# A change to a kernel

A Trainium2 kernel in raw Bass. Each change is traced through the code before it is run; then its result is given, and at the end why.

## The inputs

From the reference program:

~~~python
kernel_name = 'mk_conv_preact_d1_conv_nhwc512_r2_c3d0ce'
_drawn_inputs = setup_inputs
def setup_inputs(seed: int=0):
    np.random.seed(seed)
    _w = jnp.asarray
    def _rec_inputs():
        import jax
        import jax.numpy as jnp
        _gk = jax.random.key(seed)
        x = -0.0003957 + 1 * jax.random.normal(jax.random.fold_in(_gk, 1), (8, 56, 56, 256), jnp.float32)
        return x
    x = _rec_inputs()
    def _L0_conv_setup():
        import jax, jax.numpy as jnp
        import numpy as np
        DIM = 256
        HEADS = 8
        HEAD_DIM = DIM // HEADS
        N_WIN = 7
        TOPK = 4
        SCALE = DIM ** (-0.5)
        def _grid2seq(t, rs):
            B, C, H, W = t.shape
            rh, rw = (H // rs[0], W // rs[1])
            t = t.reshape(B, HEADS, HEAD_DIM, rh, rs[0], rw, rs[1])
            t = t.transpose(0, 1, 3, 5, 4, 6, 2)
            return (t.reshape(B, HEADS, rh * rw, rs[0] * rs[1], HEAD_DIM), rh, rw)
        def _seq2grid(t, rh, rw, rs):
            B, m, nreg, _, d = t.shape
            t = t.reshape(B, m, rh, rw, rs[0], rs[1], d)
            t = t.transpose(0, 1, 6, 2, 4, 3, 5)
            return t.reshape(B, m * d, rh * rs[0], rw * rs[1])
        key = jax.random.key(seed)
        ks = jax.random.split(key, 7)
        B, H, W = (8, 56, 56)
        x = jax.random.normal(ks[0], (B, H, W, DIM), dtype=jnp.float32)
        qkv_w = jax.random.normal(ks[1], (3 * DIM, DIM), dtype=jnp.float32) * DIM ** (-0.5)
        qkv_b = jnp.zeros((3 * DIM,), dtype=jnp.float32)
        lepe_w = jax.random.normal(ks[2], (DIM, 1, 3, 3), dtype=jnp.float32) * 0.1
        lepe_b = jnp.zeros((DIM,), dtype=jnp.float32)
        out_w = jax.random.normal(ks[3], (DIM, DIM), dtype=jnp.float32) * DIM ** (-0.5)
        out_b = jnp.zeros((DIM,), dtype=jnp.float32)
        return {'x': x, 'qkv_w': qkv_w, 'qkv_b': qkv_b, 'lepe_w': lepe_w, 'lepe_b': lepe_b, 'out_w': out_w, 'out_b': out_b}
    _L0_conv_all = _L0_conv_setup()
    _L0_conv_in = {k: v for k, v in _L0_conv_all.items() if k in ('qkv_w', 'qkv_b', 'lepe_w', 'lepe_b', 'out_w', 'out_b')}
    del _L0_conv_all
    return {'x': x, 'L0_conv_qkv_w': _L0_conv_in['qkv_w'], 'L0_conv_qkv_b': _L0_conv_in['qkv_b'], 'L0_conv_lepe_w': _L0_conv_in['lepe_w'], 'L0_conv_lepe_b': _L0_conv_in['lepe_b'], 'L0_conv_out_w': _L0_conv_in['out_w'], 'L0_conv_out_b': _L0_conv_in['out_b']}
def setup_inputs(seed=0):
    import zlib
    import numpy as np
    out = dict(_drawn_inputs(seed))
    spreads = {'L0_conv_qkv_b': (0.0, 0.1), 'L0_conv_lepe_b': (0.0, 0.1), 'L0_conv_out_b': (0.0, 0.1)}
    factors = {}
    for name, (base, spread) in spreads.items():
        noise = np.random.default_rng([zlib.crc32(name.encode()), seed]).standard_normal(out[name].shape)
        drawn = base * np.exp(spread * noise) if base else spread * noise
        out[name] = jnp.asarray(drawn.astype(out[name].dtype))
    for name, factor in factors.items():
        out[name] = (out[name] * factor).astype(out[name].dtype)
    return out
~~~

## The kernel

This version passes the check below. Lines that stand in the diff are not repeated here, as marked.

~~~python
from contextlib import ExitStack
import concourse.bass as bass
# ... lines 3 to 8 stand in the diff
P = 128
NB, H, W, C = 8, 56, 56, 256
HEADS, HD = 8, 32
NWIN, TOPK = 7, 4
RS = H // NWIN
RT = RS * RS
NREG = NWIN * NWIN
ROW = RS * W
TOK = H * W
KC = C // P
HG = P // HD
PAIRS = HEADS // 2
KEYS = TOPK * RT
CH = KEYS // P
TT = 2 * W
NT = ROW // TT
PADW = W + 2
GROUP = C // 32
# ... lines 27 to 32 stand in the diff
    x_img = x.rearrange("(b r) (j p) c -> b p (r j) c", b=NB, p=TT)
    with ExitStack() as ctx:
        def sb(name, shape, dt=F32):
            return ctx.enter_context(nc.sbuf_tensor(name, shape, dt))
        def sem(name):
            return ctx.enter_context(nc.semaphore(name))
        wqkv = sb("wqkv", [P, KC, 3 * C])
        wout = sb("wout", [P, KC, C])
        bqkv = sb("bqkv", [P, 3 * KC])
        bq_scaled = sb("bq_scaled", [P, KC])
        bout = sb("bout", [TT, C])
        taps = sb("taps", [P, KC, TAPS])
        btap = sb("btap", [P, KC])
        ident = sb("ident", [P, P])
        group = sb("group", [P, P])
        x_tok = sb("x_tok", [P, NWIN * NT * C])
        x_in = x_tok[0:TT, :].rearrange("p (t c) -> p t c", c=C)
        v_pad = x_tok[:, 0:KC * PADW * PADW].rearrange("p (k r c) -> p k r c", k=KC, r=PADW)
        xn = sb("xn", [P, KC, TOK])
        k_all = sb("k_all", [P, KC, TOK])
        v_tok = sb("v_tok", [RT, NREG, C])
        lepe = sb("lepe", [P, KC, TOK])
        q_blocks = sb("q_blocks", [P, KC, NWIN, HG, RT])
        o_row = sb("o_row", [P, KC, ROW])
        resid = sb("resid", [TT, NT, C])
        o_stage = sb("o_stage", [TT, NT, C])
        probs = sb("probs", [P, PAIRS, KEYS])
        v_row = probs[:, :, :].rearrange("p a b -> p (a b)")[:, 0:KC * ROW].rearrange("p (k t) -> p k t", k=KC)
        probs_t = sb("probs_t", [P, CH, HEADS * RT])
        k_sel = sb("k_sel", [P, 2, KC, KEYS])
        v_sel = sb("v_sel", [P, 2, CH, C])
        neg_max = sb("neg_max", [P, PAIRS])
        denom = sb("denom", [P, PAIRS])
        rdenom = sb("rdenom", [P, PAIRS])
        stats = sb("stats", [P, KC, NWIN, 6])
        mv = sb("mv", [P, KC, 2])
        dev = sb("dev", [P, KC])
        var2 = sb("var2", [P, KC])
        rstd = sb("rstd", [P, KC])
        neg_half = sb("neg_half", [P, KC])
        shift = sb("shift", [P, KC])
        x_sum = sb("x_sum", [P, KC, NREG])
        qk_mean = sb("qk_mean", [P, 2 * KC, NREG])
# ... lines 76 to 84 stand in the diff
        setup_done, zeros_done = sem("setup_done"), sem("zeros_done")
        x_turned, x_evac, stats_done, mean_done, mean_taken, var_done = map(
            sem, ("x_turned", "x_evac", "stats_done", "mean_done", "mean_taken", "var_done"))
        var_ready, scale_ready, row_normed, region_sums = map(sem, ("var_ready", "scale_ready", "row_normed", "region_sums"))
        var_eps, rstd_ready = sem("var_eps"), sem("rstd_ready")
        v_proj, k_proj, v_evac, k_evac, v_turned, v_tok_evac, pad_clear, pad_evac = map(
            sem, ("v_proj", "k_proj", "v_evac", "k_evac", "v_turned", "v_tok_evac", "pad_clear", "pad_evac"))
        means_proj, means_evac, affinity_done, top_done, lepe_done = map(
            sem, ("means_proj", "means_evac", "affinity_done", "top_done", "lepe_done"))
        q_proj, q_evac_act, q_evac_dve = sem("q_proj"), sem("q_evac_act"), sem("q_evac_dve")
        k_sel_done, scores_done, max_done, exp_done, probs_done = map(
            sem, ("k_sel_done", "scores_done", "max_done", "exp_done", "probs_done"))
        probs_turned, probs_t_evac, attn_done, o_row_done, out_proj, out_evac, resid_ready = map(
            sem, ("probs_turned", "probs_t_evac", "attn_done", "o_row_done", "out_proj", "out_evac", "resid_ready"))
        def by_region(flat):
            return flat.rearrange("p (g r c) -> p r g c", g=NWIN, r=RS)
        def by_image(flat):
            return flat.rearrange("p (r g c) -> p r g c", r=RS, g=NWIN)
        def q_block(s, k, h):
# ... lines 104 to 110 stand in the diff
        block = ctx.enter_context(nc.Block())
        @block.sync
        def _(sp):
            sp.dma_start(x_in, x_img[0]).then_inc(x_in_done, 16)
            sp.dma_start(ident[:], ident_d).then_inc(weights_in, 16)
            sp.dma_start(group[:], group_d).then_inc(weights_in, 16)
            sp.dma_start(wqkv[:], w_qkv.rearrange("(k p) o -> p k o", p=P)).then_inc(weights_in, 16)
            sp.dma_start(bqkv[:], b_qkv).then_inc(weights_in, 16)
            sp.dma_start(taps[:], w_tap).then_inc(weights_in, 16)
# ... lines 120 to 147 stand in the diff
                    sp.dma_start(x_in, x_img[b + 1]).then_inc(x_in_done, 16)
                with sp.Fori(1, NWIN) as rr:
                    store_row(b * NWIN + rr - 1)
                    regions(b, rr)
                store_row(b * NWIN + NWIN - 1)
# ... lines 153 to 159 stand in the diff
            pool.memset(q_blocks[:, :, :, :, :], 0.0).then_inc(zeros_done, 1)
            def add_bias(g):
                pool.wait_ge(resid_in, 16 * (g + 1))
                pool.tensor_tensor(resid[:], resid[:], bout[:, :].unsqueeze(1).to_broadcast([TT, NT, C]),
                                   ALU.add).then_inc(resid_ready, 1)
            def regions(b, rr):
# ... lines 166 to 180 stand in the diff
                pool.wait_ge(var_eps, b + 1)
                pool.tensor_tensor(rstd[:], var2[:], neg_half[:], ALU.pow).then_inc(rstd_ready, 1)
                wait_alone(pool, x_turned, KC * NWIN * (b + 1))
# ... lines 184 to 230 stand in the diff
                        n = KC * t + k
                        act.wait_ge(x_turned, KC * NWIN * b + n + 1)
                        act.copy(xn[:, k, ROW * t:ROW * (t + 1)], bank[n % 4][:, 0:ROW]).then_inc(x_evac, 1)
                act.wait_ge(scale_ready, b + 1)
                with act.Fori(0, NWIN) as rr:
                    g = b * NWIN + rr
# ... lines 237 to 244 stand in the diff
                                       bias=bqkv[:, 2 * KC + k:2 * KC + k + 1]).then_inc(v_evac, 1)
                    for k in range(KC):
                        act.wait_ge(k_proj, KC * g + k + 1)
# ... lines 248 to 254 stand in the diff
                act.wait_ge(means_proj, b + 1)
# ... lines 256 to 263 stand in the diff
            def settle(ins, base):
                own[0] += 1
                ins.then_inc(dve_self, 1)
                wait_alone(dve, dve_self, base + own[0])
            dve.wait_ge(weights_in, 16 * N_WEIGHTS)
# ... lines 269 to 276 stand in the diff
                for t in range(TAPS):
                    for k in range(KC):
                        src = v_pad[:, k, bass.ds(rr * RS + t // 3, RS), t % 3:t % 3 + W]
                        if t == 0:
                            ins = dve.tensor_scalar(o[k], src, taps[:, k, 0:1], btap[:, k:k + 1], ALU.mult, ALU.add)
                        else:
                            dve.wait_ge(dve_self, base + KC * (t - 1) + k + 1)
                            ins = dve.scalar_tensor_tensor(o[k], src, taps[:, k, t:t + 1], o[k], ALU.mult, ALU.add)
                        if t < TAPS - 1:
                            ins.then_inc(dve_self, 1)
                        elif k == KC - 1:
                            ins.then_inc(lepe_done, 1)
            def sums_row(b, rr):
                dve.wait_ge(row_normed, KC * (b * NWIN + rr + 1))
                for k in range(KC):
                    ins = dve.tensor_reduce(
# ... lines 293 to 351 stand in the diff
                own[0] = 0
                base = b * PER_IMAGE
                for k in range(KC):
                    last = dve.bn_aggr(mv[:, k, :], stats[:, k, :, :])
                last.then_inc(mean_done, 1)
                dve.wait_ge(mean_taken, b + 1)
                settle(dve.tensor_tensor(dev[:], mv[:, :, 0], bank[4][:, 0:KC], ALU.subtract), base)
                settle(dve.tensor_tensor(dev[:], dev[:], dev[:], ALU.mult), base)
                dve.tensor_tensor(var2[:], dev[:], mv[:, :, 1], ALU.add).then_inc(var_done, 1)
                dve.wait_ge(var_ready, b + 1)
                dve.tensor_scalar(var2[:], bank[5][:, 0:KC], EPS, None, ALU.add).then_inc(var_eps, 1)
                dve.wait_ge(rstd_ready, b + 1)
                dve.scalar_tensor_tensor(shift[:], bank[4][:, 0:KC], -1.0, rstd[:], ALU.mult,
                                         ALU.mult).then_inc(scale_ready, 1)
                sums_row(b, 0)
# ... lines 367 to 384 stand in the diff
            pe.wait_ge(zeros_done, 2)
            def project(dst, col, rr, done):
                for k in range(KC):
# ... lines 388 to 454 stand in the diff
                        last.then_inc(x_turned, 1)
                pe.wait_ge(mean_done, b + 1)
                pe.matmul(bank[4][:, 0:KC], group[:], mv[:, :, 0], start=True, stop=True).then_inc(mean_taken, 1)
# ... lines 458 to 475 stand in the diff
                            last = pe.transpose(bank[4 + reg // 2][0:RT, at:at + P],
                                                v_row[:, k, RT * reg:RT * (reg + 1)], ident[:])
# ... lines 478 to 499 stand in the diff
    from concourse.bass_utils import run_bass_kernel_spmd as run
    def chunked(a):
        a = np.asarray(a)
        return np.ascontiguousarray(np.moveaxis(a.reshape(-1, P, *a.shape[1:]), 0, 1))
    arrays = {
        "x": np.ascontiguousarray(np.asarray(x).reshape(NB * NWIN, ROW, C)),
        "w_qkv": np.ascontiguousarray(np.asarray(L0_conv_qkv_w).T),
        "w_out": np.ascontiguousarray(np.asarray(L0_conv_out_w).T),
        "b_qkv": chunked(L0_conv_qkv_b),
        "b_out": np.ascontiguousarray(np.broadcast_to(np.asarray(L0_conv_out_b), (TT, C))),
        "w_tap": chunked(np.asarray(L0_conv_lepe_w).reshape(C, TAPS)),
        "b_tap": chunked(L0_conv_lepe_b),
        "ident": np.eye(P, dtype=np.float32),
        "group": np.kron(np.eye(P // GROUP), np.full((GROUP, GROUP), 1.0 / GROUP)).astype(np.float32),
    }
    nc = bacc.Bacc("TRN2", target_bir_lowering=False, num_devices=1)
    args = [nc.dram_tensor(f"{n}_dram", list(a.shape), F32, kind="ExternalInput").ap() for n, a in arrays.items()]
    out = nc.dram_tensor("out_dram", [NB * NWIN, ROW, C], F32, kind="ExternalOutput").ap()
    attention_kernel(nc, *args, out)
    r = run(nc, [{f"{n}_dram": a for n, a in arrays.items()}], core_ids=[0])
    return r.results[0]["out_dram"].reshape(NB, H, W, C)
~~~

## The check

Each version is built for the chip and then run in the instruction-level simulator with its race detector on. The run must end, and the outputs must be finite and agree with the reference within bounds. A version can fail by a data race, a semaphore race, a deadlock, NaN or inf, wrong values, a read of memory that it has not written, or a refusal by the build. The simulator fills memory that was never written with NaN and refuses most reads of bytes that still belong to an earlier tile. The race detector takes semaphore waits and drains, with what follows from them, as order. Queue order serves between TensorE's matmuls and transposes, except in the row-tile case below; on another engine it does not order a compute instruction's write after an earlier compute instruction's read, whatever the distance. It also counts as data races, when nothing orders them, two engines on one PSUM bank and 32-partition quadrant, reads included; two matmuls from different row tiles of one tiling mode into one bank and quadrant; and two Pool instructions in which different Q7 cores both read or both write the same 16 partitions, the cores being counted from each operand's start partition. A wait on an engine's compute instruction covers its earlier compute instructions. Most reads of SBUF or PSUM bytes last written under another tensor's name are refused, padding included.

## Change 1, to the kernel above

~~~diff
--- before.py
+++ after.py
@@ -3,6 +3,7 @@
 from concourse import mybir
 F32 = mybir.dt.float32
 U32 = mybir.dt.uint32
+I32 = mybir.dt.int32
 ALU = mybir.AluOpType
 ACT = mybir.ActivationFunctionType
 AX = mybir.AxisListType
@@ -27,6 +28,9 @@
 EPS = 1e-5
 SCALE = C ** -0.5
 TAPS = 9
+IDX_BITS = 6
+BY_DMA = 3
+START = 1
 def attention_kernel(nc, x, w_qkv, w_out, b_qkv, b_out, w_tap, b_tap, ident_d, group_d, out):
     x_rows = x.rearrange("g (j p) c -> g p j c", p=TT)
     out_rows = out.rearrange("g (j p) c -> g p j c", p=TT)
@@ -76,9 +80,11 @@
         affinity = sb("affinity", [NREG, NREG])
         top = sb("top", [NREG, 8])
         top_idx = sb("top_idx", [NREG, 8], U32)
-        idx_row = sb("idx_row", [1, NREG * TOPK], U32)
+        packed_idx = sb("packed_idx", [NREG, TOPK], I32)
+        idx_row = sb("idx_row", [1, NREG], I32)
         bank = [ctx.enter_context(nc.psum_tensor(f"bank{i}", [P, 512], F32)) for i in range(8)]
         weights_in, x_in_done, idx_in = sem("weights_in"), sem("x_in_done"), sem("idx_in")
+        v_sel_done = sem("v_sel_done")
         v_sel_in = [sem("v_sel_in0"), sem("v_sel_in1")]
         resid_in, out_stored = sem("resid_in"), sem("out_stored")
         dve_self = sem("dve_self")
@@ -104,7 +110,13 @@
             return q_blocks[s, k, :, h, :].rearrange("p g (r c) -> p r g c", r=RS)
         def slot_uses(g, rc):
             return g * (4 if rc % 2 == 0 else 3) + rc // 2 + 1
+        q_bank = [bank[7], bank[3]]
         N_WEIGHTS = 8
+        def chosen(eng, rr, rc):
+            word = eng.value_load(idx_row[0:1, bass.ds(rr * NWIN + rc, 1)])
+            return [nc.s_assert_within((word >> (IDX_BITS * j)) & (2 ** IDX_BITS - 1), 0, NREG - 1,
+                                       skip_runtime_bounds_check_because="max_index gives one of the 49 regions")
+                    for j in range(TOPK)]
         def wait_alone(eng, semaphore, value):
             eng.wait_ge(semaphore, value)
             eng.wait_ge(weights_in, 16 * N_WEIGHTS)
@@ -120,28 +132,28 @@
             sp.dma_start(btap[:], b_tap).then_inc(weights_in, 16)
             sp.dma_start(wout[:], w_out.rearrange("(k p) o -> p k o", p=P)).then_inc(weights_in, 16)
             sp.dma_start(bout[:], b_out).then_inc(weights_in, 16)
+            sp.sem_inc(out_stored, START)
             def store_row(g):
-                sp.wait_ge(out_evac, 2 * g + 2)
+                sp.wait_ge(out_evac, START + 2 * g + 2)
                 sp.dma_start(out_rows[g], o_stage[:]).then_inc(out_stored, 16)
             def regions(b, rr):
                 g = b * NWIN + rr
                 for rc in range(NWIN):
                     r = g * NWIN + rc
-                    wait_alone(sp, attn_done, r - 1 if rc else r)
-                    for j in range(TOPK):
-                        reg = sp.value_load(idx_row[0:1, bass.ds((rr * NWIN + rc) * TOPK + j, 1)],
-                                            min_val=0, max_val=NREG - 1)
+                    reg = chosen(sp, rr, rc)
+                    wait_alone(sp, attn_done, START + (r - 1 if rc else r))
+                    for j in range(BY_DMA):
                         half = RT * (j % 2)
                         sp.dma_start(v_sel[half:half + RT, rc % 2, j // 2, :],
-                                     v_tok[:, bass.ds(reg, 1), :]).then_inc(v_sel_in[rc % 2], 16)
+                                     v_tok[:, bass.ds(reg[j], 1), :]).then_inc(v_sel_in[rc % 2], 16)
                     if rc == 2:
-                        sp.wait_ge(out_evac, 2 * g)
+                        sp.wait_ge(out_evac, START + 2 * g)
                         sp.dma_start(resid[:], x_rows[g]).then_inc(resid_in, 16)
             def image(b, last):
                 sp.wait_ge(top_done, b + 1)
-                sp.dma_start(idx_row[:], top_idx[:, 0:TOPK]).then_inc(idx_in, 16)
+                sp.dma_start(idx_row[:], packed_idx[:, 0:1]).then_inc(idx_in, 16)
                 wait_alone(sp, idx_in, 16 * (b + 1))
-                wait_alone(sp, v_tok_evac, 4 * NWIN * (b + 1))
+                wait_alone(sp, v_tok_evac, START + 4 * NWIN * (b + 1))
                 regions(b, 0)
                 if not last:
                     sp.wait_ge(lepe_done, NWIN * (b + 1))
@@ -153,7 +165,7 @@
             with sp.Fori(0, NB - 1) as b:
                 image(b, False)
             image(NB - 1, True)
-            sp.wait_ge(out_stored, 16 * NB * NWIN)
+            sp.wait_ge(out_stored, START + 16 * NB * NWIN)
         @block.gpsimd
         def _(pool):
             pool.memset(neg_half[:], -0.5).then_inc(zeros_done, 1)
@@ -166,15 +178,20 @@
                 g = b * NWIN + rr
                 for rc in range(NWIN):
                     r = g * NWIN + rc
-                    pool.wait_ge(scores_done, PAIRS * (r - 1) if rc else PAIRS * r)
+                    reg = chosen(pool, rr, rc)
+                    pool.wait_ge(scores_done, START + PAIRS * (r - 1 if rc else r))
                     for j in range(TOPK):
-                        reg = pool.value_load(idx_row[0:1, bass.ds((rr * NWIN + rc) * TOPK + j, 1)],
-                                              min_val=0, max_val=NREG - 1)
                         last = pool.tensor_copy(k_sel[:, rc % 2, :, RT * j:RT * (j + 1)],
-                                                k_all[:, :, bass.ds(reg * RT, RT)])
+                                                k_all[:, :, bass.ds(reg[j] * RT, RT)])
                     last.then_inc(k_sel_done, 1)
+                    pool.wait_ge(attn_done, START + (r - 1 if rc else r))
+                    pool.tensor_copy(v_sel[RT:2 * RT, rc % 2, 1, :],
+                                     v_tok[:, bass.ds(reg[BY_DMA], 1), :].rearrange("p n c -> p (n c)")
+                                     ).then_inc(v_sel_done, 1)
                     if rc == 4:
                         add_bias(g)
+            for s in (pad_evac,):
+                pool.sem_inc(s, START)
             pool.wait_ge(weights_in, 16 * N_WEIGHTS)
             with pool.Fori(0, NB) as b:
                 pool.wait_ge(zeros_done, 2)
@@ -184,47 +201,56 @@
                 pool.memset(v_pad[:, :, 0:PADW:PADW - 1, :], 0.0).then_inc(pad_clear, 1)
                 pool.memset(v_pad[:, :, 1:PADW - 1, 0:PADW:PADW - 1], 0.0).then_inc(pad_clear, 1)
                 with pool.Fori(0, NWIN) as rr:
-                    pool.wait_ge(v_evac, KC * (b * NWIN + rr + 1))
+                    pool.wait_ge(v_evac, START + KC * (b * NWIN + rr + 1))
                     for k in range(KC):
                         last = pool.tensor_copy(
                             v_pad[:, k, bass.ds(rr * RS + 1, RS), 1:1 + W].rearrange("p r (g c) -> p r g c", g=NWIN),
                             by_region(v_row[:, k, :]))
                     last.then_inc(pad_evac, 1)
                 pool.wait_ge(idx_in, 16 * (b + 1))
-                wait_alone(pool, k_evac, KC * NWIN * (b + 1))
+                wait_alone(pool, k_evac, START + KC * NWIN * (b + 1))
                 with pool.Fori(0, NWIN) as rr:
                     regions(b, rr)
         @block.scalar
         def _(act):
             act.wait_ge(weights_in, 16 * N_WEIGHTS)
             act.wait_ge(setup_done, 1)
-            def q_blocks_evac(g):
-                act.wait_ge(q_proj, 2 * g + 1)
-                for h in range(HG):
+            for s in (x_evac, v_evac, k_evac, v_tok_evac, probs_t_evac):
+                act.sem_inc(s, START)
+            def q_evac(g, k, heads):
+                act.wait_ge(q_proj, KC * g + k + 1)
+                for h in heads:
                     s = slice(HD * h, HD * (h + 1))
-                    last = act.activation(q_block(s, 0, h), by_image(bank[0][s, 0:ROW]), ACT.Identity,
-                                          bias=bq_scaled[s, 0:1], scale=SCALE)
+                    last = act.activation(q_block(s, k, h), by_image(q_bank[k][s, 0:ROW]), ACT.Identity,
+                                          bias=bq_scaled[s, k:k + 1], scale=SCALE)
                 last.then_inc(q_evac_act, 1)
-            def probs_t_out(r):
-                for c in range(CH):
-                    act.wait_ge(probs_turned, CH * r + c + 1)
-                    if c == 0:
-                        act.wait_ge(attn_done, r)
-                    act.copy(probs_t[:, c, :], bank[4 + c][:, :]).then_inc(probs_t_evac, 1)
-            def exps(r):
+            def probs_t_out(r, k):
+                act.wait_ge(probs_turned, KC * r + k + 1)
+                if k == 0:
+                    act.wait_ge(attn_done, START + r)
+                act.copy(probs_t[:, k, :], bank[4 + k][:, :]).then_inc(probs_t_evac, 1)
+            def exp(r, p):
+                act.wait_ge(max_done, PAIRS * r + p + 1)
+                act.activation(probs[:, p, :], bank[p][:, 0:KEYS], ACT.Exp, bias=neg_max[:, p:p + 1],
+                               accum_out=denom[:, p:p + 1]).then_inc(exp_done, 1)
+            def regions(b, rr, last):
+                g = b * NWIN + rr
                 for p in range(PAIRS):
-                    act.wait_ge(max_done, PAIRS * r + p + 1)
-                    if p == 0:
-                        act.wait_ge(probs_turned, CH * r)
-                    act.activation(probs[:, p, :], bank[p][:, 0:KEYS], ACT.Exp, bias=neg_max[:, p:p + 1],
-                                   accum_out=denom[:, p:p + 1]).then_inc(exp_done, 1)
-            def regions(b, rr):
-                g = b * NWIN + rr
-                q_blocks_evac(g)
-                for rc in range(NWIN):
+                    exp(g * NWIN, p)
+                for rc in range(NWIN - 1):
                     r = g * NWIN + rc
-                    exps(r)
-                    probs_t_out(r)
+                    exp(r + 1, 0)
+                    exp(r + 1, 1)
+                    probs_t_out(r, 0)
+                    exp(r + 1, 2)
+                    probs_t_out(r, 1)
+                    exp(r + 1, 3)
+                if not last:
+                    q_evac(g + 1, 0, range(HG))
+                for k in range(KC):
+                    probs_t_out(g * NWIN + NWIN - 1, k)
+                if not last:
+                    q_evac(g + 1, 1, range(HG // 2))
             with act.Fori(0, NB) as b:
                 for t in range(NWIN):
                     for k in range(KC):
@@ -237,8 +263,8 @@
                     for k in range(KC):
                         act.activation(xn[:, k, bass.ds(rr * ROW, ROW)], xn[:, k, bass.ds(rr * ROW, ROW)], ACT.Identity,
                                        bias=shift[:, k:k + 1], scale=rstd[:, k:k + 1]).then_inc(row_normed, 1)
-                    act.wait_ge(v_turned, 4 * g)
-                    act.wait_ge(pad_evac, g)
+                    act.wait_ge(v_turned, START + 4 * g)
+                    act.wait_ge(pad_evac, START + g)
                     for k in range(KC):
                         act.wait_ge(v_proj, KC * g + k + 1)
                         act.activation(by_region(v_row[:, k, :]), by_image(bank[2 + k][:, 0:ROW]), ACT.Identity,
@@ -248,7 +274,7 @@
                         act.activation(by_region(k_all[:, k, bass.ds(rr * ROW, ROW)]), by_image(bank[k][:, 0:ROW]),
                                        ACT.Identity, bias=bqkv[:, KC + k:KC + k + 1]).then_inc(k_evac, 1)
                     for m in range(4):
-                        act.wait_ge(v_turned, 4 * g + m + 1)
+                        act.wait_ge(v_turned, START + 4 * g + m + 1)
                         n = min(2, NWIN - 2 * m)
                         act.copy(v_tok[:, bass.ds(rr * NWIN + 2 * m, n), :],
                                  bank[4 + m][0:RT, 0:n * C].rearrange("p (n c) -> p n c", n=n)).then_inc(v_tok_evac, 1)
@@ -256,8 +282,11 @@
                 for m in range(2 * KC):
                     act.activation(qk_mean[:, m, :], bank[0][:, NREG * m:NREG * (m + 1)], ACT.Identity,
                                    bias=bqkv[:, m:m + 1], scale=1.0 / RT).then_inc(means_evac, 1)
-                with act.Fori(0, NWIN) as rr:
-                    regions(b, rr)
+                q_evac(b * NWIN, 0, range(HG))
+                q_evac(b * NWIN, 1, range(HG // 2))
+                with act.Fori(0, NWIN - 1) as rr:
+                    regions(b, rr, False)
+                regions(b, NWIN - 1, True)
         @block.vector
         def _(dve):
             own = [0]
@@ -269,8 +298,9 @@
             dve.tensor_scalar(bq_scaled[:], bqkv[:, 0:KC], SCALE, None, ALU.mult).then_inc(setup_done, 1)
             PER_REGION = PAIRS
             SELF_A2 = 2
-            SELF_TOP = 2
+            SELF_TOP = 5
             LEPE_ROW = KC * (TAPS - 1)
+            IN_B = SELF_A2 + SELF_TOP + NWIN * LEPE_ROW
             PER_IMAGE = SELF_A2 + SELF_TOP + NWIN * LEPE_ROW + NREG * PER_REGION
             def lepe_row(base, rr):
                 o = [lepe[:, k, bass.ds(rr * ROW, ROW)].rearrange("p (r c) -> p r c", c=W) for k in range(KC)]
@@ -293,59 +323,72 @@
                         x_sum[:, k, bass.ds(rr * NWIN, NWIN)],
                         xn[:, k, bass.ds(rr * ROW, ROW)].rearrange("p (r g c) -> p g r c", r=RS, g=NWIN), AX.XY, ALU.add)
                 ins.then_inc(region_sums, 1)
-            def q_blocks_evac(g):
-                dve.wait_ge(q_proj, 2 * g + 2)
-                for h in range(HG):
+            for s in (out_evac, o_row_done):
+                dve.sem_inc(s, START)
+            def q_evac(g):
+                dve.wait_ge(q_proj, KC * g + KC)
+                for h in range(HG // 2, HG):
                     s = slice(HD * h, HD * (h + 1))
-                    last = dve.tensor_scalar(q_block(s, 1, h), by_image(bank[1][s, 0:ROW]), SCALE,
+                    last = dve.tensor_scalar(q_block(s, 1, h), by_image(q_bank[1][s, 0:ROW]), SCALE,
                                              bq_scaled[s, 1:2], ALU.mult, ALU.add)
                 last.then_inc(q_evac_dve, 1)
-            def out_row(g):
-                dve.wait_ge(resid_ready, g + 1)
-                dve.wait_ge(out_stored, 16 * g)
-                for m in range(2):
-                    dve.wait_ge(out_proj, 2 * g + m + 1)
-                    dve.tensor_tensor(o_stage[:, 2 * m:2 * m + 2, :],
-                                      bank[2 + m][0:TT, :].rearrange("p (j c) -> p j c", j=2),
-                                      resid[:, 2 * m:2 * m + 2, :], ALU.add).then_inc(out_evac, 1)
+            def out_half(g, m):
+                if m == 0:
+                    dve.wait_ge(resid_ready, g + 1)
+                    dve.wait_ge(out_stored, START + 16 * g)
+                dve.wait_ge(out_proj, 2 * g + m + 1)
+                dve.tensor_tensor(o_stage[:, 2 * m:2 * m + 2, :],
+                                  bank[7][0:TT, :].rearrange("p (j c) -> p j c", j=2),
+                                  resid[:, 2 * m:2 * m + 2, :], ALU.add).then_inc(out_evac, 1)
             def maximum(r, p):
-                dve.wait_ge(scores_done, PAIRS * r + p + 1)
+                dve.wait_ge(scores_done, START + PAIRS * r + p + 1)
                 dve.tensor_reduce(neg_max[:, p:p + 1], bank[p][:, 0:KEYS], AX.X, ALU.max,
                                   negate=True).then_inc(max_done, 1)
-            def divide(r, p, base):
+            def invert(r, p):
                 dve.wait_ge(exp_done, PAIRS * r + p + 1)
                 dve.reciprocal(rdenom[:, p:p + 1], denom[:, p:p + 1]).then_inc(dve_self, 1)
+            def divide(p, base):
                 dve.wait_ge(dve_self, base + p + 1)
                 dve.tensor_scalar(probs[:, p, :], probs[:, p, :], rdenom[:, p:p + 1], None,
                                   ALU.mult).then_inc(probs_done, 1)
             def take_region(r, b, rr, rc):
-                dve.wait_ge(attn_done, r + 1)
+                dve.wait_ge(attn_done, START + r + 1)
                 cols = slice(RS * rc, RS * (rc + 1))
                 dve.tensor_tensor(o_row[:, :, :].rearrange("p k (r c) -> p k r c", c=W)[:, :, :, cols],
                                   bank[6][:, 0:KC * RT].rearrange("p (k r c) -> p k r c", k=KC, r=RS),
                                   lepe[:, :, bass.ds(rr * ROW, ROW)].rearrange("p k (r c) -> p k r c", c=W)[:, :, :, cols],
                                   ALU.add).then_inc(o_row_done, 1)
-            def regions(b, rr, first):
+            def regions(b, rr, first, last):
                 g = b * NWIN + rr
-                q_blocks_evac(g)
-                if not first:
-                    out_row(g - 1)
                 for rc in range(NWIN):
                     r = g * NWIN + rc
-                    base = b * PER_IMAGE + SELF_A2 + SELF_TOP + NWIN * LEPE_ROW + (rr * NWIN + rc) * PER_REGION
-                    for p in range(3):
-                        maximum(r, p)
-                    divide(r, 0, base)
+                    base = b * PER_IMAGE + IN_B + (rr * NWIN + rc) * PER_REGION
+                    maximum(r, 0)
+                    maximum(r, 1)
+                    if rc == 0 and not first:
+                        out_half(g - 1, 0)
+                    invert(r, 0)
+                    divide(0, base)
+                    invert(r, 1)
+                    if rc > 1:
+                        take_region(r - 2, b, rr, rc - 2)
+                    divide(1, base)
+                    maximum(r, 2)
                     maximum(r, 3)
-                    for p in range(1, PAIRS):
-                        divide(r, p, base)
-                    if rc > 0:
-                        take_region(r - 1, b, rr, rc - 1)
+                    if rc == 0 and not first:
+                        out_half(g - 1, 1)
+                    invert(r, 2)
+                    divide(2, base)
+                    invert(r, 3)
+                    divide(3, base)
+                take_region(g * NWIN + NWIN - 2, b, rr, NWIN - 2)
+                if not last:
+                    q_evac(g + 1)
                 take_region(g * NWIN + NWIN - 1, b, rr, NWIN - 1)
             with dve.Fori(0, NB) as b:
                 for t in range(NWIN):
                     for k in range(KC):
-                        dve.wait_ge(x_evac, KC * NWIN * b + KC * t + k + 1)
+                        dve.wait_ge(x_evac, START + KC * NWIN * b + KC * t + k + 1)
                         last = dve.bn_stats(stats[:, k, t, :], xn[:, k, ROW * t:ROW * (t + 1)])
                 last.then_inc(stats_done, 1)
                 wait_alone(dve, stats_done, b + 1)
@@ -367,18 +410,30 @@
                 wait_alone(dve, pad_clear, 2 * (b + 1))
                 with dve.Fori(1, NWIN) as rr:
                     sums_row(b, rr)
-                    dve.wait_ge(pad_evac, b * NWIN + rr + 1)
+                    dve.wait_ge(pad_evac, START + b * NWIN + rr + 1)
                     lepe_row(b * PER_IMAGE + SELF_A2 + (rr - 1) * LEPE_ROW, rr - 1)
-                lepe_row(b * PER_IMAGE + SELF_A2 + (NWIN - 1) * LEPE_ROW, NWIN - 1)
-                own[0] = SELF_A2 + NWIN * LEPE_ROW
+                own[0] = SELF_A2 + (NWIN - 1) * LEPE_ROW
                 dve.wait_ge(affinity_done, b + 1)
-                settle(dve.tensor_copy(affinity[:], bank[7][0:NREG, 0:NREG]), base)
+                settle(dve.tensor_copy(affinity[:], bank[6][0:NREG, 0:NREG]), base)
                 settle(dve.max(top[:], affinity[:]), base)
-                dve.max_index(top_idx[:], top[:], affinity[:]).then_inc(top_done, 1)
-                regions(b, 0, True)
-                with dve.Fori(1, NWIN) as rr:
-                    regions(b, rr, False)
-                out_row(b * NWIN + NWIN - 1)
+                settle(dve.max_index(top_idx[:], top[:], affinity[:]), base)
+                word = top_idx[:, TOPK - 1:TOPK]
+                for j in range(TOPK - 2, -1, -1):
+                    ins = dve.scalar_tensor_tensor(packed_idx[:, j:j + 1], word, float(2 ** IDX_BITS),
+                                                   top_idx[:, j:j + 1], ALU.mult, ALU.add)
+                    word = packed_idx[:, j:j + 1]
+                    if j:
+                        settle(ins, base)
+                    else:
+                        ins.then_inc(top_done, 1)
+                lepe_row(base + SELF_A2 + SELF_TOP + (NWIN - 1) * LEPE_ROW, NWIN - 1)
+                q_evac(b * NWIN)
+                regions(b, 0, True, False)
+                with dve.Fori(1, NWIN - 1) as rr:
+                    regions(b, rr, False, False)
+                regions(b, NWIN - 1, False, True)
+                for m in range(2):
+                    out_half(b * NWIN + NWIN - 1, m)
         @block.tensor
         def _(pe):
             pe.wait_ge(weights_in, 16 * N_WEIGHTS)
@@ -388,67 +443,85 @@
                     last = pe.matmul(dst[:, 0:ROW], wqkv[:, k, col:col + P], xn[:, k, bass.ds(rr * ROW, ROW)],
                                      start=(k == 0), stop=(k == KC - 1))
                 last.then_inc(done, 1)
-            def out_row(g):
-                pe.wait_ge(o_row_done, NWIN * (g + 1))
-                for m in range(2):
-                    for j in (2 * m, 2 * m + 1):
-                        for k in range(KC):
-                            last = pe.matmul(bank[2 + m][0:TT, C * (j % 2):C * (j % 2 + 1)],
-                                             o_row[:, k, TT * j:TT * (j + 1)], wout[:, k, :],
-                                             start=(k == 0), stop=(k == KC - 1))
-                    last.then_inc(out_proj, 1)
-            def scores(r, rc):
-                pe.wait_ge(k_sel_done, r + 1)
-                for p in range(PAIRS):
-                    k, h = divmod(2 * p, HG)
-                    pe.matmul(bank[p][:, 0:KEYS], q_blocks[:, k, rc, h:h + 2, :].rearrange("p h t -> p (h t)"),
-                              k_sel[:, rc % 2, k, :], start=True, stop=True).then_inc(scores_done, 1)
-            def turn_probs(r):
-                pe.wait_ge(probs_t_evac, CH * r)
-                for p in range(PAIRS):
-                    pe.wait_ge(probs_done, PAIRS * r + p + 1)
-                    for c in range(CH):
-                        t = pe.transpose(bank[4 + c][:, P * p:P * (p + 1)], probs[:, p, P * c:P * (c + 1)], ident[:])
-                        if p == PAIRS - 1:
-                            t.then_inc(probs_turned, 1)
+            for s in (scores_done, attn_done, v_turned):
+                pe.sem_inc(s, START)
+            def out_half(g, m):
+                if m == 0:
+                    pe.wait_ge(o_row_done, START + NWIN * (g + 1))
+                    pe.wait_ge(q_evac_act, KC * g + KC - 1)
+                pe.wait_ge(out_evac, START + 2 * g + m)
+                for j in (2 * m, 2 * m + 1):
+                    for k in range(KC):
+                        last = pe.matmul(bank[7][0:TT, C * (j % 2):C * (j % 2 + 1)],
+                                         o_row[:, k, TT * j:TT * (j + 1)], wout[:, k, :],
+                                         start=(k == 0), stop=(k == KC - 1))
+                last.then_inc(out_proj, 1)
+            def scores(r, rc, p):
+                if p == 0:
+                    pe.wait_ge(k_sel_done, r + 1)
+                k, h = divmod(2 * p, HG)
+                pe.matmul(bank[p][:, 0:KEYS], q_blocks[:, k, rc, h:h + 2, :].rearrange("p h t -> p (h t)"),
+                          k_sel[:, rc % 2, k, :], start=True, stop=True).then_inc(scores_done, 1)
+            def turn_probs(r, p):
+                k = p // 2
+                if p % 2 == 0:
+                    pe.wait_ge(probs_t_evac, START + KC * (r - 1) + k + 1)
+                pe.wait_ge(probs_done, PAIRS * r + p + 1)
+                for c in range(CH):
+                    at = P * (CH * (p % 2) + c)
+                    t = pe.transpose(bank[4 + k][:, at:at + P], probs[:, p, P * c:P * (c + 1)], ident[:])
+                if p % 2:
+                    t.then_inc(probs_turned, 1)
             def attend(g, r, rc):
-                pe.wait_ge(probs_t_evac, CH * (r + 1))
-                pe.wait_ge(v_sel_in[rc % 2], 16 * TOPK * slot_uses(g, rc))
-                pe.wait_ge(o_row_done, r)
-                for k in range(KC):
+                pe.wait_ge(v_sel_in[rc % 2], 16 * BY_DMA * slot_uses(g, rc))
+                pe.wait_ge(v_sel_done, r + 1)
+                pe.wait_ge(o_row_done, START + r)
+                for k in range(KC):
+                    pe.wait_ge(probs_t_evac, START + KC * r + k + 1)
                     for c in range(CH):
                         for h in range(HG):
                             head = HG * k + h
+                            at = RT * (2 * CH * (h // 2) + 2 * c + h % 2)
                             last = pe.matmul(bank[6][HD * h:HD * (h + 1), RT * k:RT * (k + 1)],
                                              v_sel[:, rc % 2, c, HD * head:HD * (head + 1)],
-                                             probs_t[:, c, RT * head:RT * (head + 1)],
+                                             probs_t[:, k, at:at + RT],
                                              start=(c == 0), stop=(c == CH - 1))
                 last.then_inc(attn_done, 1)
-            def regions(b, rr, first):
+            def regions(b, rr, first, last):
                 g = b * NWIN + rr
-                for k in range(KC):
-                    project(bank[k], P * k, rr, q_proj)
+                pe.wait_ge(q_evac_act, KC * g + 1)
+                scores(g * NWIN, 0, 0)
+                scores(g * NWIN, 0, 1)
                 if not first:
-                    out_row(g - 1)
-                pe.wait_ge(q_evac_act, g + 1)
+                    out_half(g - 1, 0)
+                pe.wait_ge(q_evac_act, KC * g + 2)
                 pe.wait_ge(q_evac_dve, g + 1)
+                scores(g * NWIN, 0, 2)
+                scores(g * NWIN, 0, 3)
                 if not first:
-                    pe.wait_ge(out_evac, 2 * g)
-                scores(g * NWIN, 0)
+                    out_half(g - 1, 1)
                 for rc in range(NWIN):
                     r = g * NWIN + rc
-                    turn_probs(r)
-                    if rc + 1 < NWIN:
-                        scores(r + 1, rc + 1)
-                    attend(g, r, rc)
+                    if rc == NWIN - 1 and not last:
+                        pe.wait_ge(out_evac, START + 2 * g)
+                        project(q_bank[0], 0, rr + 1, q_proj)
+                    for p in range(PAIRS):
+                        turn_probs(r, p)
+                        if rc + 1 < NWIN:
+                            scores(r + 1, rc + 1, p)
+                        if p == 1 and rc:
+                            attend(g, r - 1, rc - 1)
+                if not last:
+                    project(q_bank[1], P, rr + 1, q_proj)
+                attend(g, g * NWIN + NWIN - 1, NWIN - 1)
             with pe.Fori(0, NB) as b:
                 pe.wait_ge(x_in_done, 16 * (b + 1))
-                pe.wait_ge(out_evac, 2 * NWIN * b)
+                pe.wait_ge(out_evac, START + 2 * NWIN * b)
                 for t in range(NWIN):
                     for k in range(KC):
                         n = KC * t + k
                         if n >= 4:
-                            pe.wait_ge(x_evac, KC * NWIN * b + n - 3)
+                            pe.wait_ge(x_evac, START + KC * NWIN * b + n - 3)
                         for j in range(NT):
                             last = pe.transpose(bank[n % 4][:, TT * j:TT * (j + 1)],
                                                 x_in[:, NT * t + j, P * k:P * (k + 1)], ident[0:TT, 0:TT])
@@ -458,18 +531,18 @@
                 pe.wait_ge(var_done, b + 1)
                 pe.matmul(bank[5][:, 0:KC], group[:], var2[:], start=True, stop=True).then_inc(var_ready, 1)
                 pe.wait_ge(scale_ready, b + 1)
-                wait_alone(pe, x_evac, KC * NWIN * (b + 1))
+                wait_alone(pe, x_evac, START + KC * NWIN * (b + 1))
                 with pe.Fori(0, NWIN) as rr:
                     g = b * NWIN + rr
                     pe.wait_ge(row_normed, KC * (g + 1))
-                    pe.wait_ge(v_evac, KC * g)
+                    pe.wait_ge(v_evac, START + KC * g)
                     for k in range(KC):
                         project(bank[2 + k], 2 * C + P * k, rr, v_proj)
-                    pe.wait_ge(k_evac, KC * g)
+                    pe.wait_ge(k_evac, START + KC * g)
                     for k in range(KC):
                         project(bank[k], C + P * k, rr, k_proj)
-                    pe.wait_ge(v_evac, KC * (g + 1))
-                    wait_alone(pe, v_tok_evac, 4 * g)
+                    pe.wait_ge(v_evac, START + KC * (g + 1))
+                    wait_alone(pe, v_tok_evac, START + 4 * g)
                     for reg in range(NWIN):
                         for k in range(KC):
                             at = C * (reg % 2) + P * k
@@ -478,22 +551,26 @@
                         if reg % 2 or reg == NWIN - 1:
                             last.then_inc(v_turned, 1)
                 pe.wait_ge(region_sums, NWIN * (b + 1))
-                pe.wait_ge(k_evac, KC * NWIN * (b + 1))
+                pe.wait_ge(k_evac, START + KC * NWIN * (b + 1))
                 for m in range(2 * KC):
                     for k in range(KC):
                         last = pe.matmul(bank[0][:, NREG * m:NREG * (m + 1)], wqkv[:, k, P * m:P * (m + 1)],
                                          x_sum[:, k, :], start=(k == 0), stop=(k == KC - 1))
                 last.then_inc(means_proj, 1)
                 pe.wait_ge(means_evac, 2 * KC * (b + 1))
-                pe.wait_ge(v_tok_evac, 4 * NWIN * (b + 1))
-                for k in range(KC):
-                    last = pe.matmul(bank[7][0:NREG, 0:NREG], qk_mean[:, k, :], qk_mean[:, KC + k, :],
+                pe.wait_ge(v_tok_evac, START + 4 * NWIN * (b + 1))
+                for k in range(KC):
+                    last = pe.matmul(bank[6][0:NREG, 0:NREG], qk_mean[:, k, :], qk_mean[:, KC + k, :],
                                      start=(k == 0), stop=(k == KC - 1))
                 last.then_inc(affinity_done, 1)
-                regions(b, 0, True)
-                with pe.Fori(1, NWIN) as rr:
-                    regions(b, rr, False)
-                out_row(b * NWIN + NWIN - 1)
+                for k in range(KC):
+                    project(q_bank[k], P * k, 0, q_proj)
+                regions(b, 0, True, False)
+                with pe.Fori(1, NWIN - 1) as rr:
+                    regions(b, rr, False, False)
+                regions(b, NWIN - 1, False, True)
+                for m in range(2):
+                    out_half(b * NWIN + NWIN - 1, m)
 def kernel(x, L0_conv_qkv_w, L0_conv_qkv_b, L0_conv_lepe_w, L0_conv_lepe_b, L0_conv_out_w, L0_conv_out_b):
     import numpy as np
     import concourse.bacc as bacc
~~~

### Trace

1. Hunks in order.
- Constants `IDX_BITS = 6`, `BY_DMA = 3`, `START = 1`; new `packed_idx` [49,4] I32, `idx_row` [1,49], semaphore `v_sel_done`.
- `q_bank = [bank[7], bank[3]]`; `chosen` unpacks four indices from one word.
- SP: `sem_inc(out_stored, START)`, three `v_sel` DMAs per region, index DMA from `packed_idx[:, 0:1]`.
- Pool: new `tensor_copy` from `v_tok` into `v_sel[64:128]`; `START` offsets.
- ACT: exps run one region ahead, the `probs_turned` wait before exp is removed, q evacuation is split.
- DVE: packing, `SELF_TOP = 5`, `out_half` from bank 7, affinity from bank 6, `take_region` two regions behind.
- PE: per-pair `scores` and `turn_probs`, new `probs_t` layout, delayed `attend`, q projection of the next row.

2. Packing. The word is i0 + 64·i1 + 4096·i2 + 262144·i3, at most 48·266305 = 12,782,640, below 2^24, so the fp32 ALU is exact. Columns 2, 1, 0 of `packed_idx` are each written before they are read, with `settle` between them. Column 3 is never read, since the first `word` is `top_idx[:, 3:4]`. `chosen` shifts by 6j and masks with 63, which inverts the packing.

3. `dve_self` count. Per image there are 2 settles, then six `lepe_row` calls of 16 reach 98, the value set in `own[0]`. Copy, max, max_index, j=2 and j=1 reach 103. The last `lepe_row` has base 2+5+96 = 103 and ends at 119 = `IN_B`. Each region adds four `invert` increments. The counts agree.

4. `START`. Each offset semaphore receives its single `sem_inc` from the engine that produces it, ahead of the first producer. At r=0 `turn_probs` waits for 1+2·(−1)+0+1 = 0. Pool's first `scores_done >= 1` can only be met by the `sem_inc`, because the scores need Pool's `k_sel_done`. One doubt stays: the Trainium skill, "DMA: Bandwidth & Descriptors", says a DMA semaphore must be 0 at first DMA use, and `out_stored` holds 1 by then. That first use is the store of row 0, after seven regions.

5. Removed exp wait. Does `exp(r+1, p)` overwrite `probs[:, p]` under the transposes of region r? It waits on `max_done`, which follows `scores_done` of `scores(r+1, p)`. PE issues that matmul after `turn_probs(r, p)`, and a wait covers the engine's earlier instructions. `turn_probs(r, p)` itself waited `probs_done >= 4r+p+1`, which follows `exp(r, p)` and `invert(r, p)`. That chain also protects `bank[p]`, `neg_max` and `rdenom`; `denom` is covered by `max_done`.

6. Banks.
- Bank 3: `project(q_bank[1], ...)` follows `turn_probs(r, 3)`, hence `exp(r, 3)`. ACT reads partitions 0–63 (heads 0, 1) and DVE 64–127, which are different quadrants. `scores(.., 3)` follows `q_evac_act >= 2g+2` and `q_evac_dve >= g+1`.
- Bank 7: `out_half(g-1, 0)` comes after `q_evac_act >= 2g+1` at the head of `regions`. Half 1 waits on `out_evac` for half 0. The next projection waits `START + 2 * g`, and the first of an image follows the full `v_tok_evac` wait.
- Bank 6: the first `attend` waits on `v_sel_in`, which descends from `idx_in` and `top_done`, so the affinity copy is finished.
- Banks 4 and 5: `probs_t_evac >= START + 2(r-1)+k+1` is exactly `probs_t_out(r-1, k)`.

7. Layout. Pair p = 2k + h//2 lands in `bank[4+k]` at column 128·(2·(h//2)+c), and the odd head sits 64 further. `at = RT * (2*CH*(h//2) + 2*c + h%2)` gives 448 for h=3, c=1; the write side gives 128·3+64 = 448. For j=3 the old DMA target was half 64, chunk 1, the same as `v_sel[RT:2 * RT, rc % 2, 1, :]`. The SP count is 48 per slot use, as `attend` expects.

8. Progress. At r=3 PE runs turn(3,0), scores(4,0), turn(3,1), scores(4,1), attend(2). attend(2) needs `probs_t_out(2,1)`, which ACT issues after exp(3,2), and `o_row_done >= START+2`, which DVE gives after invert(3,1) from attend(1). scores(4,0) needs `k_sel` of region 4, behind Pool's v copy of region 3, which needs only attend(1). At rc=6 DVE's `q_evac(g+1)` needs the second projection, which PE issues before the last `attend`. No cycle appears in the first, middle or last trip.

9. New Pool copy, byte hazards. Its read of `v_tok` follows `idx_in`, and through `top_done` and `affinity_done` PE's wait on `v_tok_evac`. Its write waits `attn_done >= START + r - 1`, which is attend(r−2), the last reader of the slot; at rc=0 it waits for attend(r−1). `attend` waits `v_sel_done >= r + 1`. Both operands are in SBUF. These hazards are closed.

10. New Pool copy, neighbours. The input starts at partition 0 and the output at partition 64. Counting cores from the operand's start, core 0 writes partitions 64–79, up to core 3 on 112–127. The four copies just before it write `k_sel[:, rc % 2, ...]` from partition 0, so cores 4–7 write those same partitions. The check counts two Pool instructions with different cores writing the same 16 partitions as a race unless a wait or an explicit drain orders them. The Trainium skill, "GPSIMD Engine Reference", states that consecutive Pool instructions are no barrier between Q7 cores.
Is there a wait between them? At r=0 the only one is `pool.wait_ge(attn_done, START + 0)`, met by PE's initial `sem_inc`, which knows nothing of the `k_sel` copies. Pool never waits on `k_sel_done`. For rc ≥ 2 attend(r−2) does follow scores(r,0), so that direction is ordered there. The other direction is open inside every row: the `k_sel` copies of region r+1 wait `scores_done >= START + 4r`, the last score of region r−1, while `v_sel_done` of region r is first waited on in attend(r), much later. The other printed Pool operands start at partition 0, so the condition is new with this line.

11. Builder matters. How the builder treats `sem_inc`, `s_assert_within`, mixed U32 and I32 inputs, or a 49-partition single-element DMA is not in the printed lines, and the Trainium skill does not say. SBUF use changes by a few hundred bytes.

12. Weighing. Counts, banks, layout and progress hold. The unordered Pool pair of step 10 arises at region 0 of image 0 on every schedule, before the first store touches `out_stored` (step 4), and it recurs in each row. A refusal at build would come earlier but rests on unseen behaviour. The forecast is a data race between the `k_sel` copies and the copy into `v_sel[64:128]`.

Verdict before the run: it fails with a data race (chance of passing: 17 in 100).

### Result

The version failed with a data race.

~~~text
RaceCondition: Serialization hazard (Pool instruction with Q7 core 4 writing SBUF partitions 64-79 then Pool instruction with Q7 core 0 writing SBUF partitions 64-79): the earlier instruction is Pool instruction #28 and engine Pool is only synchronized with Pool instructions through #24 when the current instruction issues; two Q7 cores both reading, or both writing, the same 16 SBUF partitions at the same time can corrupt data and hang the Pool engine (seen on trn2 hardware). Make the Pool engine wait for the earlier instruction's completion before it issues the current one.
Earlier instruction:
I-1416 :  PL TensorCopy out=[dt.float32@k_sel_set+192:[[1024, 128], [256, 2], [1, 64]]] in=[dt.float32@k_all_set:R[Pool_tmp_1425][[6272, 128], [3136, 2], [1, 64]]]  update:S[k_sel_done]++1
Current instruction:
I-1430 :  PL TensorCopy out=[dt.float32@v_sel_set+65792:[[1024, 64], [1, 256]]] in=[dt.float32@v_tok_set:R[Pool_tmp_1435][[12544, 64], [1, 256]]]  update:S[v_sel_done]++1
~~~

## Trying a fix

Step 10 found it. Core 4 belongs to the `k_sel` copy at +192, #28, which starts at partition 0; core 0 belongs to the `v_sel` copy at +65792 = 64·1024 + 256. Pool is synchronised only through #24. Moving Pool's share to j=2, partitions 0–63, closes both directions without waits.

~~~diff
--- before.py
+++ after.py
@@ -30,5 +30,6 @@
 TAPS = 9
 IDX_BITS = 6
-BY_DMA = 3
+BY_POOL = 2
+BY_DMA = TOPK - 1
 START = 1
 def attention_kernel(nc, x, w_qkv, w_out, b_qkv, b_out, w_tap, b_tap, ident_d, group_d, out):
@@ -143,5 +144,5 @@
                     reg = chosen(sp, rr, rc)
                     wait_alone(sp, attn_done, START + (r - 1 if rc else r))
-                    for j in range(BY_DMA):
+                    for j in [j for j in range(TOPK) if j != BY_POOL]:
                         half = RT * (j % 2)
                         sp.dma_start(v_sel[half:half + RT, rc % 2, j // 2, :],
@@ -186,6 +187,6 @@
                     last.then_inc(k_sel_done, 1)
                     pool.wait_ge(attn_done, START + (r - 1 if rc else r))
-                    pool.tensor_copy(v_sel[RT:2 * RT, rc % 2, 1, :],
-                                     v_tok[:, bass.ds(reg[BY_DMA], 1), :].rearrange("p n c -> p (n c)")
+                    pool.tensor_copy(v_sel[0:RT, rc % 2, BY_POOL // 2, :],
+                                     v_tok[:, bass.ds(reg[BY_POOL], 1), :].rearrange("p n c -> p (n c)")
                                      ).then_inc(v_sel_done, 1)
                     if rc == 4:
~~~

The copy now reads and writes from partition 0, so each 16-partition group keeps one core across `k_sel`, `v_sel` and `resid` work. The DMAs take j = 0, 1 and 3, still 48 per slot use, and the four blocks of `v_sel` stay disjoint and complete. Slot waits are unchanged. The remaining risk is a second fault hidden behind region 0, such as `out_stored` starting at 1 or a semaphore race; the traced orders make passing more likely. Chance of passing: 77 in 100.

The patched version passed the check.

The pass confirms that moving Pool's copy to partitions 0–63 removes the hazard, and that `out_stored` starting at 1 and the other waits satisfy the check; the patched version was not run on a chip. The patch cures the fault and adds no wait. Three DMAs and one Pool copy per region remain, so the change gives up only its choice of index 3 for Pool. The printed lines show no second place with this hazard.

## Why change 1 failed

The rule comes from the message: two Q7 cores may not write the same 16 partitions at once, even in different tensors, so a wait or an explicit drain has to order two such instructions. Before the change the `k_sel` copies were safe because the neighbouring printed Pool operands start at partition 0, which gives each partition the same core in all of them.

The Trainium skill, "GPSIMD Engine Reference", says consecutive Pool instructions are no barrier between cores. Whether two cores meet on a chip depends on timing.

The trace in hindsight. Step 10 decided it, and it holds: it named the operand's start partition, the two cores and the `attn_done` wait that does not cover the neighbour. The reverse pair of step 10, the `v_sel` copy followed by the next `k_sel` copies, is not reported; the patched version removes it by the same move. Step 9 slips on a detail: at rc=1 `attend(r-2)` belongs to the last region of the previous row, which uses slot 0, so the last reader of slot 1 is `attend(r-3)`. The wait covers that one too, so the conclusion stands. Step 11's doubts about the builder are settled, since the build accepted the kernel. In step 4's doubt, `out_stored` still holds 1 at its first DMA in the patched version, so the simulator accepts it; the pass says nothing of that on a chip.

To carry over. When a change adds a Pool instruction whose operand starts at a different partition from the operands of other Pool instructions, count the Q7 cores from each operand's start and compare with the Pool instructions before and after it. If different cores both read or both write the same 16 partitions, check on every trip, the first included, that a wait really covers the completion of the earlier instruction and is not met by an initial increment.
